# Block loops unrolled on the sync, scalar, tensor and vector engines, with primed semaphores, padded columns and the value staging copy removed

A Trainium2 kernel in raw Bass, reviewed for correctness before it was run.

## The reference

~~~python
import numpy as np
import jax
import jax.numpy as jnp
def _softmax(x, axis=-1):
    return jax.nn.softmax(x, axis=axis)
def _gelu(x):
    return jax.nn.gelu(x, approximate=True)
def _silu(x):
    return jax.nn.silu(x)
def _sigmoid(x):
    return jax.nn.sigmoid(x)
def _layernorm(x, axis=-1, eps=1e-05):
    m = jnp.mean(x, axis=axis, keepdims=True)
    v = jnp.var(x, axis=axis, keepdims=True)
    return (x - m) / jnp.sqrt(v + eps)
def _scatter_add(tgt, idx, src, axis=0):
    return tgt.at[idx].add(src)
def _segment_sum(src, seg, n):
    return jax.ops.segment_sum(src, seg, n)
kernel_name = 'mk_rec_standalone_d1_rec_r8_ffe0c0'
def setup_inputs(seed: int=0):
    np.random.seed(seed)
    _w = jnp.asarray
    def _rec_inputs():
        import jax
        import jax.numpy as jnp
        _rk = jax.random.key(seed)
        r_xv = -9.80646e-05 + 1.00041 * jax.random.normal(jax.random.fold_in(_rk, 1), (2048, 32), jnp.float32)
        r_xi = jnp.stack([jax.random.randint(jax.random.fold_in(jax.random.fold_in(_rk, 2), 0), (2048,), 0, 1250, jnp.int32), jax.random.randint(jax.random.fold_in(jax.random.fold_in(_rk, 2), 1), (2048,), 0, 1250, jnp.int32), jax.random.randint(jax.random.fold_in(jax.random.fold_in(_rk, 2), 2), (2048,), 0, 1250, jnp.int32), jax.random.randint(jax.random.fold_in(jax.random.fold_in(_rk, 2), 3), (2048,), 3, 1250, jnp.int32), jax.random.randint(jax.random.fold_in(jax.random.fold_in(_rk, 2), 4), (2048,), 0, 1250, jnp.int32), jax.random.randint(jax.random.fold_in(jax.random.fold_in(_rk, 2), 5), (2048,), 0, 1250, jnp.int32), jax.random.randint(jax.random.fold_in(jax.random.fold_in(_rk, 2), 6), (2048,), 0, 1250, jnp.int32), jax.random.randint(jax.random.fold_in(jax.random.fold_in(_rk, 2), 7), (2048,), 0, 1250, jnp.int32), jax.random.randint(jax.random.fold_in(jax.random.fold_in(_rk, 2), 8), (2048,), 0, 1250, jnp.int32), jax.random.randint(jax.random.fold_in(jax.random.fold_in(_rk, 2), 9), (2048,), 0, 1250, jnp.int32), jax.random.randint(jax.random.fold_in(jax.random.fold_in(_rk, 2), 10), (2048,), 1, 1250, jnp.int32), jax.random.randint(jax.random.fold_in(jax.random.fold_in(_rk, 2), 11), (2048,), 1, 1250, jnp.int32), jax.random.randint(jax.random.fold_in(jax.random.fold_in(_rk, 2), 12), (2048,), 0, 9999, jnp.int32), jax.random.randint(jax.random.fold_in(jax.random.fold_in(_rk, 2), 13), (2048,), 0, 1250, jnp.int32), jax.random.randint(jax.random.fold_in(jax.random.fold_in(_rk, 2), 14), (2048,), 0, 1250, jnp.int32), jax.random.randint(jax.random.fold_in(jax.random.fold_in(_rk, 2), 15), (2048,), 2, 1250, jnp.int32), jax.random.randint(jax.random.fold_in(jax.random.fold_in(_rk, 2), 16), (2048,), 0, 1250, jnp.int32), jax.random.randint(jax.random.fold_in(jax.random.fold_in(_rk, 2), 17), (2048,), 0, 1250, jnp.int32), jax.random.randint(jax.random.fold_in(jax.random.fold_in(_rk, 2), 18), (2048,), 0, 1250, jnp.int32), jax.random.randint(jax.random.fold_in(jax.random.fold_in(_rk, 2), 19), (2048,), 0, 1250, jnp.int32), jax.random.randint(jax.random.fold_in(jax.random.fold_in(_rk, 2), 20), (2048,), 0, 1250, jnp.int32), jax.random.randint(jax.random.fold_in(jax.random.fold_in(_rk, 2), 21), (2048,), 0, 1250, jnp.int32), jax.random.randint(jax.random.fold_in(jax.random.fold_in(_rk, 2), 22), (2048,), 0, 1250, jnp.int32), jax.random.randint(jax.random.fold_in(jax.random.fold_in(_rk, 2), 23), (2048,), 0, 1250, jnp.int32), jax.random.randint(jax.random.fold_in(jax.random.fold_in(_rk, 2), 24), (2048,), 0, 1250, jnp.int32), jax.random.randint(jax.random.fold_in(jax.random.fold_in(_rk, 2), 25), (2048,), 1, 1250, jnp.int32), jax.random.randint(jax.random.fold_in(jax.random.fold_in(_rk, 2), 26), (2048,), 1, 1250, jnp.int32), jax.random.randint(jax.random.fold_in(jax.random.fold_in(_rk, 2), 27), (2048,), 2, 9999, jnp.int32), jax.random.randint(jax.random.fold_in(jax.random.fold_in(_rk, 2), 28), (2048,), 0, 1250, jnp.int32), jax.random.randint(jax.random.fold_in(jax.random.fold_in(_rk, 2), 29), (2048,), 0, 1250, jnp.int32), jax.random.randint(jax.random.fold_in(jax.random.fold_in(_rk, 2), 30), (2048,), 1, 1250, jnp.int32), jax.random.randint(jax.random.fold_in(jax.random.fold_in(_rk, 2), 31), (2048,), 0, 1250, jnp.int32)], axis=1)
        return (r_xv, r_xi)
    r_xv, r_xi = _rec_inputs()
    def _L0_rec_setup():
        import jax, jax.numpy as jnp
        import numpy as np
        F = 32
        V = 1250
        D = 496
        H = 1024
        OUT = 1
        B = 2048
        key = jax.random.key(seed)
        ks = jax.random.split(key, 8)
        xv = jax.random.normal(ks[0], (B, F), dtype=jnp.float32)
        xi = jax.random.randint(ks[1], (B, F), 0, V, dtype=jnp.int64)
        emb = jax.random.normal(ks[2], (F, V, D), dtype=jnp.float32) * 0.05
        W1 = jax.random.normal(ks[3], (F, H), dtype=jnp.float32) * (1.0 / np.sqrt(F))
        b1 = jax.random.normal(ks[4], (H,), dtype=jnp.float32) * 0.01
        W2 = jax.random.normal(ks[5], (H + D, OUT), dtype=jnp.float32) * (1.0 / np.sqrt(H + D))
        b2 = jax.random.normal(ks[6], (OUT,), dtype=jnp.float32) * 0.01
        return {'xv': xv, 'xi': xi, 'emb': emb, 'W1': W1, 'b1': b1, 'W2': W2, 'b2': b2}
    _L0_rec_all = _L0_rec_setup()
    _L0_rec_in = {k: v for k, v in _L0_rec_all.items() if k in ('emb', 'W1', 'b1', 'W2', 'b2')}
    del _L0_rec_all
    return {'r_xv': r_xv, 'r_xi': r_xi, 'L0_rec_emb': _L0_rec_in['emb'], 'L0_rec_W1': _L0_rec_in['W1'], 'L0_rec_b1': _L0_rec_in['b1'], 'L0_rec_W2': _L0_rec_in['W2'], 'L0_rec_b2': _L0_rec_in['b2']}
def reference(r_xv, r_xi, L0_rec_emb, L0_rec_W1, L0_rec_b1, L0_rec_W2, L0_rec_b2):
    import jax
    import jax.numpy as jnp
    def _L0_rec_ref(xv, xi, emb, W1, b1, W2, b2):
        import jax, jax.numpy as jnp
        import numpy as np
        F = 32
        V = 1250
        D = 496
        H = 1024
        OUT = 1
        B = 2048
        gathered = jax.vmap(lambda table, idx: table[idx], in_axes=(0, 1), out_axes=1)(emb, xi)
        e = gathered * xv[:, :, None]
        s = jnp.sum(e, axis=1)
        qi = 0.5 * (s * s - jnp.sum(e * e, axis=1))
        h = jax.nn.relu(xv @ W1 + b1)
        x = jnp.concatenate([qi, h], axis=1)
        return x @ W2 + b2
    y = _L0_rec_ref(r_xv, r_xi, L0_rec_emb, L0_rec_W1, L0_rec_b1, L0_rec_W2, L0_rec_b2)
    return y
_drawn_inputs = setup_inputs
def setup_inputs(seed=0):
    import zlib
    import numpy as np
    out = dict(_drawn_inputs(seed))
    spreads = {}
    factors = {'L0_rec_b1': 6.749}
    for name, (base, spread) in spreads.items():
        noise = np.random.default_rng([zlib.crc32(name.encode()), seed]).standard_normal(out[name].shape)
        drawn = base * np.exp(spread * noise) if base else spread * noise
        out[name] = jnp.asarray(drawn.astype(out[name].dtype))
    for name, factor in factors.items():
        out[name] = (out[name] * factor).astype(out[name].dtype)
    return out
~~~

## The kernel before

This version passed the check below.

~~~python
from contextlib import ExitStack
import concourse.bass as bass
from concourse import mybir
ALU = mybir.AluOpType
ACT = mybir.ActivationFunctionType
F32 = mybir.dt.float32
I32 = mybir.dt.int32
P = 128
GROUPS = 4
COLS = P // GROUPS
def fm_kernel(nc, index, value, value_t, emb, w1, b1, w2, b2, out):
    fields, batch = value_t.shape
    rows, dim = emb.shape
    vocab = rows // fields
    hidden = w1.shape[1]
    per = P // fields
    blocks = batch // P
    quads = P // (GROUPS * per)
    gathers = index.shape[1]
    in_block = quads * GROUPS
    halves = hidden // 512
    pairs = 2
    pair_arrived = 16 * GROUPS // pairs
    assert per * quads == COLS and gathers == blocks * in_block and dim <= 512
    with ExitStack() as ctx:
        def sb(name, shape, dt=F32):
            return ctx.enter_context(nc.sbuf_tensor(name, shape, dt))
        def psum(name, shape):
            return ctx.enter_context(nc.psum_tensor(name, shape, F32))
        def sem(name):
            return ctx.enter_context(nc.semaphore(name))
        index_raw = sb("index_raw", [P, gathers], I32)
        index_wrap = sb("index_wrap", [P, gathers])
        index_rows = sb("index_rows", [P, gathers], I32)
        values = sb("values", [P, 2, gathers + in_block])
        first_row = sb("first_row", [P, 1])
        last_row = sb("last_row", [P, 1])
        own_row = sb("own_row", [P, per])
        ones = sb("ones", [P, 1])
        weights = sb("weights", [P, 2, quads, GROUPS, COLS])
        gathered = sb("gathered", [P, quads, GROUPS, dim])
        weighted = sb("weighted", [P, GROUPS + halves + 1, 512])
        w2_all = sb("w2_all", [P, dim + hidden])
        w1_b1 = sb("w1_b1", [fields + 1, hidden])
        value_rows = sb("value_rows", [fields + 1, batch])
        value_now = sb("value_now", [fields + 1, P])
        sum_squared = sb("sum_squared", [P, 512])
        norms = sb("norms", [P, quads, GROUPS])
        norms_scaled = sb("norms_scaled", [P, quads, GROUPS])
        norms_spread = sb("norms_spread", [P, GROUPS, quads, per])
        parts = sb("parts", [P, 2 + halves])
        partial = sb("partial", [P, 1])
        y = sb("y", [P, blocks + 1])
        squares = psum("squares", [P, GROUPS, 512])
        sum_ps = psum("sum_ps", [P, 512])
        hidden_ps = psum("hidden_ps", [P, halves, 512])
        norm_ps = psum("norm_ps", [P, 512])
        first_loaded = sem("first_loaded")
        index_loaded = sem("index_loaded")
        values_loaded = sem("values_loaded")
        w1_loaded = sem("w1_loaded")
        w2_loaded = sem("w2_loaded")
        rows_known = sem("rows_known")
        setup = sem("setup")
        index_ready = sem("index_ready")
        weights_ready = sem("weights_ready")
        fetched = [[sem(f"fetched{s}_{half}") for half in range(pairs)] for s in range(quads)]
        squared = sem("squared")
        normed = sem("normed")
        summed = sem("summed")
        sum_squared_ready = sem("sum_squared_ready")
        sum_squared_used = sem("sum_squared_used")
        value_now_ready = sem("value_now_ready")
        hidden_ready = sem("hidden_ready")
        hidden_used = sem("hidden_used")
        scaled = sem("scaled")
        spread_ready = sem("spread_ready")
        norm_ready = sem("norm_ready")
        partial_ready = sem("partial_ready")
        y_ready = sem("y_ready")
        stored = sem("stored")
        block = ctx.enter_context(nc.Block())
        @block.sync
        def _(sp):
            sp.dma_start(index_raw[:, 0:in_block], index[:, 0:in_block]).then_inc(first_loaded, 16)
            sp.dma_start(values[:, 0, 0:gathers], value).then_inc(values_loaded, 16)
            sp.dma_start(index_raw[:, in_block:gathers], index[:, in_block:]
                         ).then_inc(index_loaded, 16)
            sp.dma_start(w2_all[:], w2.rearrange("n o -> o n").to_broadcast([P, dim + hidden])
                         ).then_inc(w2_loaded, 16)
            sp.dma_start(parts[:, 1 + halves:], b2.to_broadcast([P, 1])).then_inc(w2_loaded, 16)
            by_block = out.rearrange("(c p) o -> p (c o)", p=P)
            with sp.Fori(0, blocks) as i:
                sp.wait_ge(y_ready, i + 2)
                sp.dma_start(by_block[:, bass.ds(i, 1)], y[:, bass.ds(i + 1, 1)]).then_inc(stored, 16)
            sp.wait_ge(stored, 16 * blocks)
        @block.gpsimd
        def _(pool):
            for b in range(per):
                nc.gpsimd.iota(first_row[b * fields:(b + 1) * fields, :], [[0, 1]], base=0,
                               channel_multiplier=vocab,
                               allow_small_or_imprecise_dtypes=True).then_inc(rows_known, 1)
            for i in range(blocks):
                if i < 2:
                    pool.wait_ge(index_ready, i + 1)
                for s in range(quads):
                    if i > 0:
                        pool.wait_ge(squared, ((i - 1) * quads + s + 1) * pairs)
                        pool.wait_ge(summed, (i - 1) * quads + s + 1)
                    for j in range(GROUPS):
                        g = i * in_block + s * GROUPS + j
                        nc.gpsimd.indirect_dma_start(
                            out=gathered[:, s, j, :], out_offset=None, in_=emb,
                            in_offset=bass.IndirectOffsetOnAxis(ap=index_rows[:, g:g + 1], axis=0),
                        ).then_inc(fetched[s][j // pairs], 16)
        @block.scalar
        def _(act):
            act.dma_start(w1_b1[0:fields, :], w1).then_inc(w1_loaded, 16)
            act.dma_start(w1_b1[fields:fields + 1, :], b1).then_inc(w1_loaded, 16)
            act.dma_start(value_rows[0:fields, :], value_t).then_inc(w1_loaded, 16)
            with act.Fori(0, blocks) as i:
                for s in range(quads):
                    for half in range(pairs):
                        pair = slice(pairs * half, pairs * half + pairs)
                        act.wait_ge(fetched[s][half], i * pair_arrived + pair_arrived)
                        act.wait_ge(normed, i * in_block + (s * GROUPS + pairs * (half + 1)))
                        nc.scalar.activation(squares[:, pair, 0:dim],
                                             gathered[:, s, pair], ACT.Square).then_inc(squared, 1)
                act.wait_ge(summed, i * quads + quads)
                act.wait_ge(sum_squared_used, i + 1)
                nc.scalar.activation(sum_squared[:, 0:dim], sum_ps[:, 0:dim],
                                     ACT.Square).then_inc(sum_squared_ready, 1)
        @block.tensor
        def _(pe):
            def sum_norms(k):
                pe.wait_ge(spread_ready, k)
                pe.wait_ge(partial_ready, k)
                nc.tensor.matmul(norm_ps[:, 0:1], norms_spread[:], ones[:], start=True, stop=True
                                 ).then_inc(norm_ready, 1)
            pe.wait_ge(w1_loaded, 48)
            with pe.Fori(0, blocks // 2) as pair_of_blocks:
                for parity in range(2):
                    i = pair_of_blocks * 2 + parity
                    pe.wait_ge(weights_ready, i + 1)
                    pe.wait_ge(sum_squared_ready, i + 1)
                    for s in range(quads):
                        for half in range(pairs):
                            pe.wait_ge(fetched[s][half], i * pair_arrived + pair_arrived)
                        for j in range(GROUPS):
                            last = nc.tensor.matmul(sum_ps[j * COLS:(j + 1) * COLS, 0:dim],
                                                    weights[:, parity, s, j, :], gathered[:, s, j, :],
                                                    start=(s == 0), stop=(s == quads - 1),
                                                    tile_position=(0, j * COLS))
                        last.then_inc(summed, 1)
                        if s == 0:
                            sum_norms(i + 1)
                        if s == 2:
                            pe.wait_ge(value_now_ready, i + 1)
                            pe.wait_ge(hidden_used, i * halves + halves)
                            for h in range(halves):
                                last = nc.tensor.matmul(hidden_ps[:, h, :], value_now[:],
                                                        w1_b1[:, h * 512:(h + 1) * 512],
                                                        start=True, stop=True)
                            last.then_inc(hidden_ready, 1)
            sum_norms(blocks + 1)
        @block.vector
        def _(dve):
            done = [0]
            def step(instruction):
                done[0] += 1
                instruction.then_inc(setup, 1)
                dve.wait_ge(setup, done[0])
            def rows_of(columns):
                step(nc.vector.tensor_scalar(index_wrap[:, columns], index_raw[:, columns], 0.0,
                                             float(vocab), ALU.is_lt, ALU.mult))
                step(nc.vector.scalar_tensor_tensor(
                    index_wrap[:, columns], index_wrap[:, columns], first_row[:],
                    index_raw[:, columns], ALU.add, ALU.add))
                nc.vector.tensor_scalar(index_rows[:, columns], index_wrap[:, columns], first_row[:],
                                        last_row[:], ALU.max, ALU.min).then_inc(index_ready, 1)
            def refill_weights(i, parity):
                for s in range(quads):
                    last = nc.vector.tensor_tensor(
                        weights[:, parity, s, :, s * per:(s + 1) * per],
                        values[:, 0, bass.ds(i * in_block + s * GROUPS, GROUPS)
                               ].unsqueeze(2).to_broadcast([P, GROUPS, per]),
                        own_row[:].unsqueeze(1).to_broadcast([P, GROUPS, per]), ALU.mult)
                last.then_inc(weights_ready, 1)
            def finish(k):
                dve.wait_ge(norm_ready, k + 1)
                nc.vector.tensor_tensor(y[:, bass.ds(k, 1)], partial[:], norm_ps[:, 0:1], ALU.add
                                        ).then_inc(y_ready, 1)
            dve.wait_ge(rows_known, per)
            step(nc.vector.tensor_scalar(last_row[:], first_row[:], float(vocab - 1), None, ALU.add))
            dve.wait_ge(first_loaded, 16)
            rows_of(slice(0, in_block))
            nc.vector.memset(weights[:], 0.0)
            nc.vector.memset(values[:, :, gathers:], 0.0)
            nc.vector.memset(ones[:], 1.0)
            nc.vector.memset(partial[:], 0.0)
            nc.vector.memset(norms_spread[:], 0.0)
            step(nc.vector.memset(own_row[:], 0.0))
            dve.sem_inc(normed, GROUPS)
            dve.sem_inc(sum_squared_ready, 1)
            dve.sem_inc(sum_squared_used, 1)
            dve.sem_inc(hidden_used, halves)
            dve.sem_inc(spread_ready, 1)
            dve.sem_inc(partial_ready, 1)
            for b in range(per):
                last = nc.vector.memset(own_row[b * fields:(b + 1) * fields, b:b + 1], 1.0)
            step(last)
            dve.wait_ge(values_loaded, 16)
            refill_weights(0, 0)
            step(nc.vector.tensor_tensor(values[:, 1, 0:gathers], values[:, 0, 0:gathers],
                                         values[:, 0, 0:gathers], ALU.mult))
            dve.wait_ge(index_loaded, 16)
            rows_of(slice(in_block, gathers))
            dve.wait_ge(w1_loaded, 48)
            step(nc.vector.memset(value_rows[fields:fields + 1, :], 1.0))
            dve.wait_ge(w2_loaded, 32)
            with dve.Fori(0, blocks // 2) as pair_of_blocks:
                for parity in range(2):
                    i = pair_of_blocks * 2 + parity
                    nc.vector.tensor_copy(value_now[:], value_rows[:, bass.ds(i * P, P)]
                                          ).then_inc(value_now_ready, 1)
                    for s in range(quads):
                        for j in range(GROUPS):
                            if j % pairs == 0:
                                dve.wait_ge(squared, i * (quads * pairs) + (s * pairs + j // pairs + 1))
                            nc.vector.scalar_tensor_tensor(
                                weighted[:, j, 0:dim], squares[:, j, 0:dim], -0.5, w2_all[:, 0:dim],
                                ALU.mult, ALU.mult, accum_out=norms[:, s, j:j + 1]).then_inc(normed, 1)
                        if s == 1:
                            finish(i)
                        if s == 3:
                            dve.wait_ge(summed, i * quads + 1)
                            refill_weights(i + 1, 1 - parity)
                        if s == 4:
                            dve.wait_ge(hidden_ready, i + 1)
                            for h in range(halves):
                                nc.vector.scalar_tensor_tensor(
                                    weighted[:, GROUPS + h, :], hidden_ps[:, h, :], 0.0,
                                    w2_all[:, dim + h * 512:dim + (h + 1) * 512], ALU.max, ALU.mult,
                                    accum_out=parts[:, 1 + h:2 + h]).then_inc(hidden_used, 1)
                    dve.wait_ge(normed, i * in_block + (in_block + GROUPS))
                    nc.vector.tensor_tensor(
                        norms_scaled[:].rearrange("p s j -> p (s j)"),
                        norms[:].rearrange("p s j -> p (s j)"),
                        values[:, 1, bass.ds(i * in_block, in_block)], ALU.mult).then_inc(scaled, 1)
                    dve.wait_ge(scaled, i + 1)
                    nc.vector.tensor_tensor(
                        norms_spread[:],
                        norms_scaled[:].rearrange("p s j -> p j s").unsqueeze(3).to_broadcast(
                            [P, GROUPS, quads, per]),
                        own_row[:].unsqueeze(1).unsqueeze(1).to_broadcast([P, GROUPS, quads, per]),
                        ALU.mult).then_inc(spread_ready, 1)
                    dve.wait_ge(sum_squared_ready, i + 2)
                    nc.vector.scalar_tensor_tensor(
                        weighted[:, GROUPS + halves, 0:dim], sum_squared[:, 0:dim], 0.5, w2_all[:, 0:dim],
                        ALU.mult, ALU.mult, accum_out=parts[:, 0:1]).then_inc(sum_squared_used, 1)
                    dve.wait_ge(sum_squared_used, i + 2)
                    dve.wait_ge(hidden_used, i * halves + 2 * halves)
                    nc.vector.tensor_reduce(partial[:], parts[:], mybir.AxisListType.X, ALU.add
                                            ).then_inc(partial_ready, 1)
            dve.wait_ge(partial_ready, blocks + 1)
            finish(blocks)
def kernel(r_xv, r_xi, L0_rec_emb, L0_rec_W1, L0_rec_b1, L0_rec_W2, L0_rec_b2):
    import numpy as np
    import concourse.bacc as bacc
    from concourse.bass_utils import run_bass_kernel_spmd
    batch, fields = r_xv.shape
    per = P // fields
    quads = COLS // per
    def by_gather(a):
        a = np.asarray(a).reshape(batch // P, GROUPS, quads, per, fields)
        return np.ascontiguousarray(a.transpose(3, 4, 0, 2, 1).reshape(P, -1))
    emb = np.asarray(L0_rec_emb)
    arrays = {
        "index": by_gather(r_xi),
        "value": by_gather(r_xv),
        "value_t": np.ascontiguousarray(np.asarray(r_xv).T),
        "emb": emb.reshape(-1, emb.shape[2]),
        "w1": np.asarray(L0_rec_W1),
        "b1": np.asarray(L0_rec_b1).reshape(1, -1),
        "w2": np.asarray(L0_rec_W2),
        "b2": np.asarray(L0_rec_b2).reshape(1, 1),
    }
    nc = bacc.Bacc("TRN2", target_bir_lowering=False, num_devices=1)
    args = [nc.dram_tensor(n, a.shape, mybir.dt.from_np(a.dtype), kind="ExternalInput").ap()
            for n, a in arrays.items()]
    out = nc.dram_tensor("out", (batch, 1), F32, kind="ExternalOutput").ap()
    fm_kernel(nc, *args, out)
    return run_bass_kernel_spmd(nc, [arrays], core_ids=[0]).results[0]["out"]
~~~

## The change

The hardware loops over the 16 batch blocks become Python loops, so every slice and semaphore target is a constant. The dummy first round then goes away: the vector engine no longer pre-increments six semaphores, `values` and `y` lose their padding, and first-trip waits are skipped instead. With static slices the tensor engine reads its hidden-layer operand directly from `value_rows`, so `value_now` and its per-block copy disappear. The norm matmul is now gated by `spread_ready` and `y_ready`.

~~~diff
--- before.py
+++ after.py
@@ -31,9 +31,9 @@
             return ctx.enter_context(nc.semaphore(name))
         index_raw = sb("index_raw", [P, gathers], I32)
         index_wrap = sb("index_wrap", [P, gathers])
         index_rows = sb("index_rows", [P, gathers], I32)
-        values = sb("values", [P, 2, gathers + in_block])
+        values = sb("values", [P, 2, gathers])
         first_row = sb("first_row", [P, 1])
         last_row = sb("last_row", [P, 1])
         own_row = sb("own_row", [P, per])
         ones = sb("ones", [P, 1])
@@ -42,16 +42,15 @@
         weighted = sb("weighted", [P, GROUPS + halves + 1, 512])
         w2_all = sb("w2_all", [P, dim + hidden])
         w1_b1 = sb("w1_b1", [fields + 1, hidden])
         value_rows = sb("value_rows", [fields + 1, batch])
-        value_now = sb("value_now", [fields + 1, P])
         sum_squared = sb("sum_squared", [P, 512])
         norms = sb("norms", [P, quads, GROUPS])
         norms_scaled = sb("norms_scaled", [P, quads, GROUPS])
         norms_spread = sb("norms_spread", [P, GROUPS, quads, per])
         parts = sb("parts", [P, 2 + halves])
         partial = sb("partial", [P, 1])
-        y = sb("y", [P, blocks + 1])
+        y = sb("y", [P, blocks])
         squares = psum("squares", [P, GROUPS, 512])
         sum_ps = psum("sum_ps", [P, 512])
         hidden_ps = psum("hidden_ps", [P, halves, 512])
         norm_ps = psum("norm_ps", [P, 512])
@@ -69,9 +68,9 @@
         normed = sem("normed")
         summed = sem("summed")
         sum_squared_ready = sem("sum_squared_ready")
         sum_squared_used = sem("sum_squared_used")
-        value_now_ready = sem("value_now_ready")
+        ones_ready = sem("ones_ready")
         hidden_ready = sem("hidden_ready")
         hidden_used = sem("hidden_used")
         scaled = sem("scaled")
         spread_ready = sem("spread_ready")
@@ -82,18 +81,18 @@
         block = ctx.enter_context(nc.Block())
         @block.sync
         def _(sp):
             sp.dma_start(index_raw[:, 0:in_block], index[:, 0:in_block]).then_inc(first_loaded, 16)
-            sp.dma_start(values[:, 0, 0:gathers], value).then_inc(values_loaded, 16)
+            sp.dma_start(values[:, 0], value).then_inc(values_loaded, 16)
             sp.dma_start(index_raw[:, in_block:gathers], index[:, in_block:]
                          ).then_inc(index_loaded, 16)
             sp.dma_start(w2_all[:], w2.rearrange("n o -> o n").to_broadcast([P, dim + hidden])
                          ).then_inc(w2_loaded, 16)
             sp.dma_start(parts[:, 1 + halves:], b2.to_broadcast([P, 1])).then_inc(w2_loaded, 16)
             by_block = out.rearrange("(c p) o -> p (c o)", p=P)
-            with sp.Fori(0, blocks) as i:
-                sp.wait_ge(y_ready, i + 2)
-                sp.dma_start(by_block[:, bass.ds(i, 1)], y[:, bass.ds(i + 1, 1)]).then_inc(stored, 16)
+            for i in range(blocks):
+                sp.wait_ge(y_ready, i + 1)
+                sp.dma_start(by_block[:, i:i + 1], y[:, i:i + 1]).then_inc(stored, 16)
             sp.wait_ge(stored, 16 * blocks)
         @block.gpsimd
         def _(pool):
             for b in range(per):
@@ -117,53 +116,57 @@
         def _(act):
             act.dma_start(w1_b1[0:fields, :], w1).then_inc(w1_loaded, 16)
             act.dma_start(w1_b1[fields:fields + 1, :], b1).then_inc(w1_loaded, 16)
             act.dma_start(value_rows[0:fields, :], value_t).then_inc(w1_loaded, 16)
-            with act.Fori(0, blocks) as i:
+            for i in range(blocks):
                 for s in range(quads):
                     for half in range(pairs):
                         pair = slice(pairs * half, pairs * half + pairs)
-                        act.wait_ge(fetched[s][half], i * pair_arrived + pair_arrived)
-                        act.wait_ge(normed, i * in_block + (s * GROUPS + pairs * (half + 1)))
+                        act.wait_ge(fetched[s][half], (i + 1) * pair_arrived)
+                        if i + s > 0:
+                            act.wait_ge(normed, (i * quads + s - 1) * GROUPS + pairs * (half + 1))
                         nc.scalar.activation(squares[:, pair, 0:dim],
                                              gathered[:, s, pair], ACT.Square).then_inc(squared, 1)
-                act.wait_ge(summed, i * quads + quads)
-                act.wait_ge(sum_squared_used, i + 1)
+                act.wait_ge(summed, (i + 1) * quads)
+                if i > 0:
+                    act.wait_ge(sum_squared_used, i)
                 nc.scalar.activation(sum_squared[:, 0:dim], sum_ps[:, 0:dim],
                                      ACT.Square).then_inc(sum_squared_ready, 1)
         @block.tensor
         def _(pe):
-            def sum_norms(k):
-                pe.wait_ge(spread_ready, k)
-                pe.wait_ge(partial_ready, k)
+            def sum_norms(i):
+                pe.wait_ge(spread_ready, i + 1)
+                if i > 0:
+                    pe.wait_ge(y_ready, i)
                 nc.tensor.matmul(norm_ps[:, 0:1], norms_spread[:], ones[:], start=True, stop=True
                                  ).then_inc(norm_ready, 1)
             pe.wait_ge(w1_loaded, 48)
-            with pe.Fori(0, blocks // 2) as pair_of_blocks:
-                for parity in range(2):
-                    i = pair_of_blocks * 2 + parity
-                    pe.wait_ge(weights_ready, i + 1)
-                    pe.wait_ge(sum_squared_ready, i + 1)
-                    for s in range(quads):
-                        for half in range(pairs):
-                            pe.wait_ge(fetched[s][half], i * pair_arrived + pair_arrived)
-                        for j in range(GROUPS):
-                            last = nc.tensor.matmul(sum_ps[j * COLS:(j + 1) * COLS, 0:dim],
-                                                    weights[:, parity, s, j, :], gathered[:, s, j, :],
-                                                    start=(s == 0), stop=(s == quads - 1),
-                                                    tile_position=(0, j * COLS))
-                        last.then_inc(summed, 1)
-                        if s == 0:
-                            sum_norms(i + 1)
-                        if s == 2:
-                            pe.wait_ge(value_now_ready, i + 1)
-                            pe.wait_ge(hidden_used, i * halves + halves)
-                            for h in range(halves):
-                                last = nc.tensor.matmul(hidden_ps[:, h, :], value_now[:],
-                                                        w1_b1[:, h * 512:(h + 1) * 512],
-                                                        start=True, stop=True)
-                            last.then_inc(hidden_ready, 1)
-            sum_norms(blocks + 1)
+            for i in range(blocks):
+                pe.wait_ge(weights_ready, i + 1)
+                for s in range(quads):
+                    for half in range(pairs):
+                        pe.wait_ge(fetched[s][half], (i + 1) * pair_arrived)
+                    if s == 0 and i > 0:
+                        pe.wait_ge(sum_squared_ready, i)
+                    for j in range(GROUPS):
+                        last = nc.tensor.matmul(sum_ps[j * COLS:(j + 1) * COLS, 0:dim],
+                                                weights[:, i % 2, s, j, :], gathered[:, s, j, :],
+                                                start=(s == 0), stop=(s == quads - 1),
+                                                tile_position=(0, j * COLS))
+                    last.then_inc(summed, 1)
+                    if s == 0 and i > 0:
+                        sum_norms(i - 1)
+                    if s == 2:
+                        if i == 0:
+                            pe.wait_ge(ones_ready, 1)
+                        else:
+                            pe.wait_ge(hidden_used, i * halves)
+                        for h in range(halves):
+                            last = nc.tensor.matmul(hidden_ps[:, h, :], value_rows[:, i * P:(i + 1) * P],
+                                                    w1_b1[:, h * 512:(h + 1) * 512],
+                                                    start=True, stop=True)
+                        last.then_inc(hidden_ready, 1)
+            sum_norms(blocks - 1)
         @block.vector
         def _(dve):
             done = [0]
             def step(instruction):
@@ -177,94 +180,80 @@
                     index_wrap[:, columns], index_wrap[:, columns], first_row[:],
                     index_raw[:, columns], ALU.add, ALU.add))
                 nc.vector.tensor_scalar(index_rows[:, columns], index_wrap[:, columns], first_row[:],
                                         last_row[:], ALU.max, ALU.min).then_inc(index_ready, 1)
-            def refill_weights(i, parity):
-                for s in range(quads):
+            def refill_weights(i):
+                for s in range(quads):
+                    at = slice(i * in_block + s * GROUPS, i * in_block + (s + 1) * GROUPS)
                     last = nc.vector.tensor_tensor(
-                        weights[:, parity, s, :, s * per:(s + 1) * per],
-                        values[:, 0, bass.ds(i * in_block + s * GROUPS, GROUPS)
-                               ].unsqueeze(2).to_broadcast([P, GROUPS, per]),
+                        weights[:, i % 2, s, :, s * per:(s + 1) * per],
+                        values[:, 0, at].unsqueeze(2).to_broadcast([P, GROUPS, per]),
                         own_row[:].unsqueeze(1).to_broadcast([P, GROUPS, per]), ALU.mult)
                 last.then_inc(weights_ready, 1)
-            def finish(k):
-                dve.wait_ge(norm_ready, k + 1)
-                nc.vector.tensor_tensor(y[:, bass.ds(k, 1)], partial[:], norm_ps[:, 0:1], ALU.add
+            def finish(i):
+                dve.wait_ge(norm_ready, i + 1)
+                nc.vector.tensor_tensor(y[:, i:i + 1], partial[:], norm_ps[:, 0:1], ALU.add
                                         ).then_inc(y_ready, 1)
             dve.wait_ge(rows_known, per)
             step(nc.vector.tensor_scalar(last_row[:], first_row[:], float(vocab - 1), None, ALU.add))
             dve.wait_ge(first_loaded, 16)
             rows_of(slice(0, in_block))
             nc.vector.memset(weights[:], 0.0)
-            nc.vector.memset(values[:, :, gathers:], 0.0)
             nc.vector.memset(ones[:], 1.0)
-            nc.vector.memset(partial[:], 0.0)
-            nc.vector.memset(norms_spread[:], 0.0)
             step(nc.vector.memset(own_row[:], 0.0))
-            dve.sem_inc(normed, GROUPS)
-            dve.sem_inc(sum_squared_ready, 1)
-            dve.sem_inc(sum_squared_used, 1)
-            dve.sem_inc(hidden_used, halves)
-            dve.sem_inc(spread_ready, 1)
-            dve.sem_inc(partial_ready, 1)
             for b in range(per):
                 last = nc.vector.memset(own_row[b * fields:(b + 1) * fields, b:b + 1], 1.0)
             step(last)
             dve.wait_ge(values_loaded, 16)
-            refill_weights(0, 0)
-            step(nc.vector.tensor_tensor(values[:, 1, 0:gathers], values[:, 0, 0:gathers],
-                                         values[:, 0, 0:gathers], ALU.mult))
+            refill_weights(0)
+            step(nc.vector.tensor_tensor(values[:, 1], values[:, 0], values[:, 0], ALU.mult))
             dve.wait_ge(index_loaded, 16)
             rows_of(slice(in_block, gathers))
             dve.wait_ge(w1_loaded, 48)
-            step(nc.vector.memset(value_rows[fields:fields + 1, :], 1.0))
+            nc.vector.memset(value_rows[fields:fields + 1, :], 1.0).then_inc(ones_ready, 1)
             dve.wait_ge(w2_loaded, 32)
-            with dve.Fori(0, blocks // 2) as pair_of_blocks:
-                for parity in range(2):
-                    i = pair_of_blocks * 2 + parity
-                    nc.vector.tensor_copy(value_now[:], value_rows[:, bass.ds(i * P, P)]
-                                          ).then_inc(value_now_ready, 1)
-                    for s in range(quads):
-                        for j in range(GROUPS):
-                            if j % pairs == 0:
-                                dve.wait_ge(squared, i * (quads * pairs) + (s * pairs + j // pairs + 1))
+            for i in range(blocks):
+                for s in range(quads):
+                    for j in range(GROUPS):
+                        if j % pairs == 0:
+                            dve.wait_ge(squared, (i * quads + s) * pairs + j // pairs + 1)
+                        nc.vector.scalar_tensor_tensor(
+                            weighted[:, j, 0:dim], squares[:, j, 0:dim], -0.5, w2_all[:, 0:dim],
+                            ALU.mult, ALU.mult, accum_out=norms[:, s, j:j + 1]).then_inc(normed, 1)
+                    if s == 1 and i > 0:
+                        finish(i - 1)
+                    if s == 3 and i + 1 < blocks:
+                        dve.wait_ge(summed, i * quads + 1)
+                        refill_weights(i + 1)
+                    if s == 4:
+                        dve.wait_ge(hidden_ready, i + 1)
+                        for h in range(halves):
                             nc.vector.scalar_tensor_tensor(
-                                weighted[:, j, 0:dim], squares[:, j, 0:dim], -0.5, w2_all[:, 0:dim],
-                                ALU.mult, ALU.mult, accum_out=norms[:, s, j:j + 1]).then_inc(normed, 1)
-                        if s == 1:
-                            finish(i)
-                        if s == 3:
-                            dve.wait_ge(summed, i * quads + 1)
-                            refill_weights(i + 1, 1 - parity)
-                        if s == 4:
-                            dve.wait_ge(hidden_ready, i + 1)
-                            for h in range(halves):
-                                nc.vector.scalar_tensor_tensor(
-                                    weighted[:, GROUPS + h, :], hidden_ps[:, h, :], 0.0,
-                                    w2_all[:, dim + h * 512:dim + (h + 1) * 512], ALU.max, ALU.mult,
-                                    accum_out=parts[:, 1 + h:2 + h]).then_inc(hidden_used, 1)
-                    dve.wait_ge(normed, i * in_block + (in_block + GROUPS))
-                    nc.vector.tensor_tensor(
-                        norms_scaled[:].rearrange("p s j -> p (s j)"),
-                        norms[:].rearrange("p s j -> p (s j)"),
-                        values[:, 1, bass.ds(i * in_block, in_block)], ALU.mult).then_inc(scaled, 1)
-                    dve.wait_ge(scaled, i + 1)
-                    nc.vector.tensor_tensor(
-                        norms_spread[:],
-                        norms_scaled[:].rearrange("p s j -> p j s").unsqueeze(3).to_broadcast(
-                            [P, GROUPS, quads, per]),
-                        own_row[:].unsqueeze(1).unsqueeze(1).to_broadcast([P, GROUPS, quads, per]),
-                        ALU.mult).then_inc(spread_ready, 1)
-                    dve.wait_ge(sum_squared_ready, i + 2)
-                    nc.vector.scalar_tensor_tensor(
-                        weighted[:, GROUPS + halves, 0:dim], sum_squared[:, 0:dim], 0.5, w2_all[:, 0:dim],
-                        ALU.mult, ALU.mult, accum_out=parts[:, 0:1]).then_inc(sum_squared_used, 1)
-                    dve.wait_ge(sum_squared_used, i + 2)
-                    dve.wait_ge(hidden_used, i * halves + 2 * halves)
-                    nc.vector.tensor_reduce(partial[:], parts[:], mybir.AxisListType.X, ALU.add
-                                            ).then_inc(partial_ready, 1)
-            dve.wait_ge(partial_ready, blocks + 1)
-            finish(blocks)
+                                weighted[:, GROUPS + h, :], hidden_ps[:, h, :], 0.0,
+                                w2_all[:, dim + h * 512:dim + (h + 1) * 512], ALU.max, ALU.mult,
+                                accum_out=parts[:, 1 + h:2 + h]).then_inc(hidden_used, 1)
+                dve.wait_ge(normed, (i + 1) * in_block)
+                nc.vector.tensor_tensor(
+                    norms_scaled[:].rearrange("p s j -> p (s j)"),
+                    norms[:].rearrange("p s j -> p (s j)"),
+                    values[:, 1, i * in_block:(i + 1) * in_block], ALU.mult).then_inc(scaled, 1)
+                dve.wait_ge(scaled, i + 1)
+                nc.vector.tensor_tensor(
+                    norms_spread[:],
+                    norms_scaled[:].rearrange("p s j -> p j s").unsqueeze(3).to_broadcast(
+                        [P, GROUPS, quads, per]),
+                    own_row[:].unsqueeze(1).unsqueeze(1).to_broadcast([P, GROUPS, quads, per]),
+                    ALU.mult).then_inc(spread_ready, 1)
+                dve.wait_ge(sum_squared_ready, i + 1)
+                nc.vector.scalar_tensor_tensor(
+                    weighted[:, GROUPS + halves, 0:dim], sum_squared[:, 0:dim], 0.5, w2_all[:, 0:dim],
+                    ALU.mult, ALU.mult, accum_out=parts[:, 0:1]).then_inc(sum_squared_used, 1)
+                dve.wait_ge(sum_squared_used, i + 1)
+                dve.wait_ge(hidden_used, (i + 1) * halves)
+                nc.vector.tensor_reduce(partial[:], parts[:], mybir.AxisListType.X, ALU.add
+                                        ).then_inc(partial_ready, 1)
+            dve.wait_ge(partial_ready, blocks)
+            finish(blocks - 1)
 def kernel(r_xv, r_xi, L0_rec_emb, L0_rec_W1, L0_rec_b1, L0_rec_W2, L0_rec_b2):
     import numpy as np
     import concourse.bacc as bacc
     from concourse.bass_utils import run_bass_kernel_spmd
~~~

## The check

The check is the build for the chip, then a run in the instruction-level simulator with its race detector on. The run must end, and the outputs must be finite and agree with the reference within bounds. The ways it can end:

A. it passes
B. a data race: two accesses to the same memory (SBUF, PSUM or DRAM) that nothing orders, a PSUM bank conflict among them
C. a semaphore race: a wait that different increments can meet, or an increment or clear that is not ordered with a wait and can change what the wait sees
D. deadlock or hang: instructions wait on each other for ever, whether the build finds the cycle, the simulator stops, or the run times out
E. NaN or inf turns up in an output or on the way
F. wrong values: finite, but they differ from the reference by more than the check allows
G. a read of memory that was never written or still holds another tile's data, or an access out of bounds
H. the build refuses the kernel: no space, an operand or instruction that the hardware rules do not allow, or a check of the builder such as low-precision accumulation
I. the chip stops the program with an error

## The review, before the run

Sizes: `per` 4, `quads` 8, `blocks` 16, `in_block` 32, `gathers` 512, `halves` 2, `pair_arrived` 32.

**`partial`, the least trusted place.** The old `sum_norms` waited for `partial_ready`, so `norm_ready` also proved that the reduction had finished. The new one waits for `spread_ready` and `y_ready` only, and `spread_ready` is incremented before the `tensor_reduce`. So `finish(i - 1)` reads `partial[:]` with no direct wait on its producer. That is a VectorE read after write, which the VectorE page of the Trainium skill says program order alone does not make safe.

Another chain does order it:
- Before its s=1 work in block i, VectorE waits for `squared` ≥ 16i+3.
- That increment is ScalarE's (i, s=1, half 0) activation, which waited for `normed` ≥ 32i+2.
- `normed` reaches 32i+2 at VectorE's (i, s=0, j=1) instruction, issued after block i−1's `tensor_reduce`.

A later compute instruction's increment covers earlier compute on its engine. The passing kernel already relied on that in `step(last)` and `last.then_inc(weights_ready, 1)`. The last block has no such chain, and there `dve.wait_ge(partial_ready, blocks)` is explicit, with exactly 16 increments. Closed.

**Removed primes, recounted.**
- `normed`: ScalarE's target drops by 4 to `(i * quads + s - 1) * GROUPS + pairs * (half + 1)`. At i=0, s=1 this is 2 or 4, both reachable. VectorE waits for 32(i+1).
- `sum_squared_ready`: TensorE waits for i and VectorE for i+1, against one increment per block. The TensorE wait moved below the `fetched` waits but still precedes the `start=True` matmuls.
- `sum_squared_used`: ScalarE waits for i, VectorE for i+1.
- `hidden_used`: TensorE waits for 2i and VectorE for 2(i+1), with two increments per block.
- `norm_ready`: `sum_norms(i)` makes it i+1, and `finish(i)` waits for i+1.
- `y_ready`: `finish(i)` makes it i+1. The sync engine waits for i+1 before storing column i. `stored` ends at 256.

**`norm_ps` and `norms_spread`.** `sum_norms(i)` overwrites `norm_ps` after `y_ready` ≥ i, meaning `finish(i - 1)` has read it. VectorE rewrites `norms_spread` at the end of block i, after `finish(i - 1)` waited for `norm_ready` ≥ i. The first use follows a full write, so the dropped memsets of `norms_spread` and `partial` leave no unwritten read.

**`value_rows`.** Rows 0–31 and `w1_b1` arrive under `w1_loaded` ≥ 48. Row 32 is set under `ones_ready`, awaited by TensorE at i=0, s=2. VectorE never reads it, so dropping `step` is harmless. The slice is [33, 128], the shape of the former `value_now`.

**Double-buffered `weights`.** `weights[:, (i+1) % 2]` is refilled after `summed` ≥ 8i+1, which follows every block i−1 matmul in TensorE order. The `i + 1 < blocks` guard removes the out-of-range refill, so the padding is not needed.

**PSUM.** 4+1+2+1 banks make eight. `squares` handoffs stay two banks at a time. `sum_ps` and `hidden_ps` are rewritten only after their readers' increments.

**Gathers.** Two DMAs give 32 per block on each `fetched` semaphore. Reissue still waits for both `squared` and `summed`, so the next block's increments cannot satisfy the current wait.

**Deadlock.** TensorE at block i, s=0 needs the gathers of block i, VectorE results from block i−1 and ScalarE's end of block i−1. VectorE's s=1 `finish(i - 1)` needs that TensorE work, and its s=4 needs TensorE's s=2. ScalarE's end of block i needs `sum_squared_used` from block i−1. No cycle. The tail `sum_norms(15)` needs `y_ready` 15, supplied in block 15 at s=1.

**Shapes and numerics.** Static slices match the former dynamic ones, `values[:, 1]` is written in full, and the arithmetic order is unchanged.

Chances: A 91%, B 4%, C 1%, D 1%, E 0.5%, F 0.5%, G 0.5%, H 1%, I 0.5%.

Forecast: A

## The result

The version passed the check. It also gave the right result on a Trainium2 chip.

## Which parts matter

Each of these was run through the same check:

- the change without its part at lines 125 to 137 (from `act.wait_ge(fetched[s][half], i * pair_arrived + pair_arrived)`) of the kernel before: deadlocked ("DeadlockException: Deadlock detected! / simulate(): machine quiescent with 18 timeline(s) still parked — deadlock: /   core 0 I-1881: parked on SemWait { wait: SyncWait { sync_type: semaphore, id: 126, ant_name: Some("normed"), wait_mode: sem_ge_imm, wait_value: Some(2), wait_reg: None }, receive_overhead_ns: 8 }")

## Why

The change removes a dummy first round and renumbers the waits tied to it. What has to be checked is that each new target is reachable and still high enough for the access it guards, and that each dropped wait is needless or replaced.

**Priming of `normed`.** The old vector setup ran `dve.sem_inc(normed, GROUPS)`, which gave ScalarE a head start of 4. The new code drops it, and ScalarE waits under `if i + s > 0:` for `(i * quads + s - 1) * GROUPS + pairs * (half + 1)`. That count is reached once VectorE has read the same pair of `squares` banks one step earlier.

The run with lines 125 to 137 left as before shows that ScalarE's targets cannot stay as they were once the prime is dropped. On its first trip the old target is 0·32 + (0·4 + 2·1) = 2, the value in the message. In ScalarE's code that wait stands before the first activation, which is the first increment of `squared`. In VectorE's code the wait for `squared` ≥ 1 stands before the first instruction that increments `normed`. ScalarE therefore waits for VectorE, which waits for ScalarE.

Those lines also hold the old waits of `sum_norms`. With the new calls they would ask for a count one too low, but the run stopped earlier and does not test that.

**`partial`.** `sum_norms(i)` no longer waits for `partial_ready`, and `spread_ready` is incremented before the `tensor_reduce`. `norm_ready` ≥ i+1 therefore does not show that block i's reduction into `partial` has finished. The order comes from another chain:
- VectorE's s=1 work in block i waits for `squared` ≥ 16i+3.
- ScalarE's activation that gives this count waited for `normed` ≥ 32i+2.
- VectorE reaches that count at (i, s=0, j=1), after block i−1's reduction in program order.

The position `if s == 1 and i > 0:` matters. After the s=0 work, the highest `squared` target is 16i+2. Its activation waited for `normed` no further than 32i, reached at (i−1, s=7, j=3), before the reduction. A `finish(i - 1)` placed at s=0 would lose the chain (not run). The last block has no later trip, so `dve.wait_ge(partial_ready, blocks)` stands there, with 16 increments.

**`norm_ps`.** `sum_norms(i)` overwrites it after `pe.wait_ge(y_ready, i)`, so `finish(i - 1)` has read it.

**The other PSUM hand-offs.** `sum_squared_ready` ≥ i precedes the `start=True` matmuls into `sum_ps`. `hidden_used` ≥ 2i precedes those into `hidden_ps`, with two increments per block.

**Direct reads of `value_rows`.** TensorE now takes its operand from the tensor that VectorE completes with the row of ones. `pe.wait_ge(ones_ready, 1)` at block 0 orders that write before every later read, and nothing rewrites `value_rows`. Without it, row 32 could be read before it was written (not run).

**Padding.** `if s == 3 and i + 1 < blocks:` prevents a refill for block 16, which would index past the 512 columns of `values`. `y` needs 16 columns because the dummy column is gone.

The full version's pass shows that the check found no race, no hang and no wrong value in it. It does not show which chain the race detector credits for `partial`.

## On a chip

The VectorE page of the Trainium skill says that program order alone does not make a VectorE read after write safe on silicon; the `tensor_reduce` to `finish` hand-off of `partial` does not rest on program order alone. By the code, eight other VectorE instructions stand between the two in the looped case and a semaphore wait in the last block; the same page measured, in the cases it tried, that either one intervening instruction or a semaphore removes the stale read. The result states that this version was also right on a Trainium2 chip.

## The review in hindsight

The forecast was right. The deciding step was to notice that `norm_ready` no longer covers the reduction, and then to look for another path: "`normed` reaches 32i+2 at VectorE's (i, s=0, j=1) instruction, issued after block i−1's `tensor_reduce`." The targets in that chain recount correctly, and the last block was treated separately, with its explicit wait.

The recount of the removed primes was the other necessary step. Its line "At i=0, s=1 this is 2 or 4, both reachable" is the check that the old ScalarE targets fail without the prime, as the deadlocked run shows.

One thing could have been added: the chain exists at s=1 and not at s=0. Stating that would have shown how little room the placement of `finish` leaves.

## What to carry to other kernels

When initial semaphore increments are removed, recompute every wait on those semaphores on all engines, for the first trip and the later ones; ScalarE left on the old numbers deadlocked here before its first activation. When a wait is dropped because another semaphore seems to imply it, check where in program order that semaphore is incremented relative to the write being protected. For a value that one VectorE instruction writes and a later one reads, look for a semaphore path from the write to the read, since the VectorE page does not accept program order alone.
